# A change to a kernel

A Trainium2 kernel in raw Bass. Each change is traced through the code before it is run; then its result is given, and at the end why.

## The inputs

From the reference program:

~~~python
kernel_name = 'mk_recurrent_d1_jaxref_r8_b968c3'
_drawn_inputs = setup_inputs
def setup_inputs(seed: int=0):
    np.random.seed(seed)
    _w = jnp.asarray
    def _L0_attn_setup():
        import jax, jax.numpy as jnp
        import numpy as np
        H, P, N, DM = (32, 64, 64, 128)
        DI = H * P
        TH = H * (N // 2)
        DPROJ = 2 * DI + 2 * N + H + TH + H
        def _rms(x, w, eps=1e-05):
            return x * jax.lax.rsqrt(jnp.mean(x * x, -1, keepdims=True) + eps) * w
        key = jax.random.key(seed)
        ks = jax.random.split(key, 5)
        return {'u': jax.random.normal(ks[0], (2, 256, DM), jnp.float32), 'in_proj_w': jax.random.normal(ks[1], (DPROJ, DM), jnp.float32) * (1.0 / np.sqrt(DM)), 'dt_bias': jax.random.normal(ks[2], (H,), jnp.float32), 'A_log': jnp.log(jax.random.uniform(ks[3], (H,), jnp.float32, 1.0, 16.0)), 'D': jnp.ones((H,), jnp.float32), 'B_norm_w': jnp.ones((N,), jnp.float32), 'C_norm_w': jnp.ones((N,), jnp.float32), 'B_bias': jnp.ones((H, N), jnp.float32), 'C_bias': jnp.ones((H, N), jnp.float32), 'norm_w': jnp.ones((DI,), jnp.float32), 'out_proj_w': jax.random.normal(ks[4], (DM, DI), jnp.float32) * (1.0 / np.sqrt(DI))}
    _L0_attn_in = _L0_attn_setup()
    def _L0_ffn_setup():
        import jax, jax.numpy as jnp
        import numpy as np
        FP8_E4M3_MAX = 448.0
        def fake_quant_fp8(t):
            amax = jnp.max(jnp.abs(t))
            scale = FP8_E4M3_MAX / jnp.maximum(amax, 1e-12)
            q = (t * scale).astype(jnp.float8_e4m3fn).astype(jnp.float32)
            return q / scale
        key = jax.random.key(seed)
        k1, k2, k3 = jax.random.split(key, 3)
        d_in, d_out = (128, 128)
        x = jax.random.normal(k1, (4, 1024, d_in), dtype=jnp.float32)
        weight = jax.random.normal(k2, (d_out, d_in), dtype=jnp.float32) * (1.0 / np.sqrt(d_in))
        bias = jax.random.normal(k3, (d_out,), dtype=jnp.float32) * 0.01
        return {'x': x, 'weight': weight, 'bias': bias}
    _L0_ffn_in = _L0_ffn_setup()
    _d = {'L0_attn_u': _L0_attn_in['u'], 'L0_attn_in_proj_w': _L0_attn_in['in_proj_w'], 'L0_attn_dt_bias': _L0_attn_in['dt_bias'], 'L0_attn_A_log': _L0_attn_in['A_log'], 'L0_attn_D': _L0_attn_in['D'], 'L0_attn_B_norm_w': _L0_attn_in['B_norm_w'], 'L0_attn_C_norm_w': _L0_attn_in['C_norm_w'], 'L0_attn_B_bias': _L0_attn_in['B_bias'], 'L0_attn_C_bias': _L0_attn_in['C_bias'], 'L0_attn_norm_w': _L0_attn_in['norm_w'], 'L0_attn_out_proj_w': _L0_attn_in['out_proj_w'], 'L0_ffn_weight': _L0_ffn_in['weight'], 'L0_ffn_bias': _L0_ffn_in['bias']}
    _x0 = _d['L0_attn_u']
    _d['L0_attn_u'] = jax.random.normal(jax.random.fold_in(jax.random.key(seed), 1), (4, 1024, 128), dtype=_x0.dtype)
    del _x0
    return _d
def setup_inputs(seed=0):
    import zlib
    import numpy as np
    out = dict(_drawn_inputs(seed))
    spreads = {'L0_attn_D': (1.0, 0.6),
     'L0_attn_B_norm_w': (1.0, 0.6),
     'L0_attn_C_norm_w': (1.0, 0.6),
     'L0_attn_B_bias': (1.0, 0.6),
     'L0_attn_C_bias': (1.0, 0.6),
     'L0_attn_norm_w': (1.0, 0.2)}
    factors = {'L0_ffn_bias': 8.0}
    for name, (base, spread) in spreads.items():
        noise = np.random.default_rng([zlib.crc32(name.encode()), seed]).standard_normal(out[name].shape)
        drawn = base * np.exp(spread * noise) if base else spread * noise
        out[name] = jnp.asarray(drawn.astype(out[name].dtype))
    for name, factor in factors.items():
        out[name] = (out[name] * factor).astype(out[name].dtype)
    return out
~~~

## The kernel

This version passes the check below. Parts that the changes do not touch are left out, as marked.

~~~python
from contextlib import ExitStack
import concourse.bass as bass
from concourse import mybir
F32 = mybir.dt.float32
BF16 = mybir.dt.bfloat16
FP8 = mybir.dt.float8e4
ALU = mybir.AluOpType
ACT = mybir.ActivationFunctionType
AX = mybir.AxisListType
P = 128
H, HD, N, DM = 32, 64, 64, 128
DI = H * HD
BATCH, L = 4, 1024
TOK = BATCH * L
NC = TOK // P
CS = 4
ST = CS * P
NS = TOK // ST
NQ = H // 4
NP = H // 2
SPB = L // ST
# ... lines 22 to 26 left out
TRI = 3
NB3 = (P + TRI - 1) // TRI
MASK_ROWS = 2 * NB3 - 1
# ... lines 30 to 37 stand in the diff
PLACES = ((slice(0, 2), slice(0, 2)), (slice(2, 3), slice(3, 4)), (slice(3, 4), slice(2, 3)))
FP8_MAX = 448.0
def bcast(ap, shape):
    return ap.to_broadcast(shape)
DUP = 16 * 4
def spread(sp, K, p, landed):
    for j in range(2):
        h = 2 * p + j
        for d in range(2):
            r = 64 * j + 32 * d
# ... lines 48 to 54 stand in the diff
        def sem(name):
            return ctx.enter_context(nc.semaphore(name))
        ps = [ctx.enter_context(nc.psum_tensor(f"a_ps{i}", [P, 512], F32)) for i in range(6)]
# ... lines 58 to 62 left out
        xnT = sb("a_xnT", [P, TOK])
        tcT = sb("a_tcT", [P, TOK])
# ... lines 65 to 82 left out
        cumT = sb("a_cumT", [3 * H, TOK], BF16)
        own = sb("a_own", [P, ST], BF16)
        later = sb("a_later", [P, CS, P], BF16)
        earlier = sb("a_earlier", [P, CS, P], BF16)
        s = [s_all[:, i, :] for i in range(4)]
        cum3 = dl[:, 0:NC * 3 * H // 2].bitcast(BF16).rearrange("p (c k) -> p c k", k=3 * H)
        rnd, ang = tcT[:, 5 * ST:6 * ST], dl[:, 3 * ST:4 * ST]
        ones, ident = K["ones"], K["ident"]
        zx_nat = tmp[:].rearrange("p (a m) -> p a m", a=NC)
# ... lines 92 to 97 stand in the diff
        wv = sb("a_wv", [P, 2, P])
        wq = sb("a_wq", [P, P], BF16)
        bias4 = sb("a_bias4", [1, ST])
        half = sb("a_half", [P, ST], FP8)
        xq = sb("a_xq", [P, 2, ST], BF16)
        by_two = lambda a: big[:, a * ST:(a + 2) * ST].rearrange("p (i t) -> p i t", i=2)
        fv, fmag, fgate, small = by_two(0), by_two(2), by_two(4), big[:, 6 * ST:7 * ST]
# ... lines 105 to 108 left out
        masks_stored = sem("a_masks_stored")
# ... lines 110 to 121 left out
        adt_done, lin_t, lin_taken = sem("a_adt_done"), sem("a_lin_t"), sem("a_lin_taken")
        cum_t, after_t, dec_done, tot_t, shift_t = sem("a_cum_t"), sem("a_after_t"), sem("a_dec_done"), sem("a_tot_t"), sem("a_shift_t")
        cut, left = sem("a_cut"), sem("a_left")
        cumT_t, cumT_a, cumT_v = sem("a_cumT_t"), sem("a_cumT_a"), sem("a_cumT_v")
        am_done, am_t, am2_done, sc_t, sc_done = sem("a_am_done"), sem("a_am_t"), sem("a_am2_done"), sem("a_sc_t"), sem("a_sc_done")
        w_scaled, x_scaled, xq_done, g_t, g_done = sem("a_w_scaled"), sem("a_x_scaled"), sem("a_xq_done"), sem("a_g_t"), sem("a_g_done")
# ... lines 128 to 133 stand in the diff
        @block.sync
        def _(sp):
# ... lines 136 to 160 left out
            for i, bias in enumerate((b_bias, c_bias)):
                r = 16 + 32 * i
                sp.dma_start(prm[r:r + 16, :], bias.rearrange("(q a) n -> q (a n)", a=2)).then_inc(prm_loaded, 16)
                src = bias.rearrange("(q a) (f j) -> q a f j", a=2, f=2)
                dst = prm[r + 16:r + 32, :].rearrange("q (a f j) -> q a f j", a=2, f=2)
                for f in range(2):
                    sp.dma_start(dst[:, :, f, :], src[:, :, 1 - f, :]).then_inc(prm_loaded, 16)
            sp.dma_start(stage2[:, 10 * P:11 * P], ffn_w).then_inc(prm_loaded, 16)
            sp.dma_start(wo_nat, w_out).then_inc(wo_loaded, 16)
            def fill(dst, src, n):
                sp.dma_start(dst, bcast(src.unsqueeze(1), [src.shape[0], n, ST])).then_inc(masks_stored, 16)
            four = lambda a: a.rearrange("r c s -> r (c s)")
            pick = K["pick"][:].rearrange("r (n t) -> r n t", t=ST)
            cum = K["cum"][:].rearrange("r b h t -> r (b h) t")
            sp.wait_ge(masks, 1)
            fill(pick[0:MASK_ROWS], four(later[0:MASK_ROWS]), 8)
            fill(pick[MASK_ROWS:OWN_T], own[MASK_ROWS:OWN_T, :], 8)
            fill(pick[OWN_T:OWN_S], own[OWN_T:OWN_S, :], 8)
# ... lines 179 to 185 stand in the diff
            sp.wait_ge(tc_done, BATCH)
            sp.dma_start(tc_d.rearrange("s p t -> p s t"), by_super(tcT)).then_inc(stored[1], 16)
            sp.wait_ge(bcT_out, 8)
            sp.dma_start(bc_d.rearrange("s p t -> p s t"), by_super(tmp)).then_inc(stored[2], 16)
# ... lines 190 to 192 left out
            sp.wait_ge(cumT_a, 2)
            sp.wait_ge(cumT_v, 2)
            for i in range(3):
# ... lines 196 to 205 stand in the diff
            for i in range(3):
                sp.wait_ge(stored[i], 16)
        @block.gpsimd
        def _(pool):
            n = [0]
            def link(ins):
                n[0] += 1
                ins.then_inc(pch, 1)
                pool.wait_ge(pch, n[0])
            def diagonal(tile, base):
                link(nc.gpsimd.affine_select(out=tile, in_=tile, compare_op=ALU.not_equal, fill=1.0, base=base,
                                             pattern=[[-1, P]], channel_multiplier=1))
            link(nc.gpsimd.memset(ident[:], 0.0))
            diagonal(ident[:], 0)
            pool.sem_inc(ident_ready, 1)
            link(nc.gpsimd.memset(ones[:], 1.0))
            link(nc.gpsimd.memset(K["ident_bf"][:], 0.0))
# ... lines 223 to 225 left out
            link(nc.gpsimd.affine_select(out=mats[:, 0, :], in_=ones[:], compare_op=ALU.is_ge, fill=0.0, base=0,
                                         pattern=[[1, P]], channel_multiplier=-1))
            diagonal(mats[:, 1, :], -1)
            diagonal(mats[:, 2, :], P - 1)
            link(nc.gpsimd.affine_select(out=mats[:, 3, :], in_=ones[:], compare_op=ALU.is_ge, fill=0.0, base=-1,
                                         pattern=[[-1, P]], channel_multiplier=1))
# ... lines 232 to 236 left out
            def token(tile, rows, value, base):
                link(nc.gpsimd.affine_select(out=tile[0:rows, 0, :], in_=tile[0:rows, 0, :], compare_op=ALU.not_equal,
                                             fill=value, base=base, pattern=[[1, P]], channel_multiplier=-TRI))
            link(nc.gpsimd.memset(later[0:MASK_ROWS, 0, :], 1.0))
            link(nc.gpsimd.affine_select(out=later[0:MASK_ROWS, 0, :], in_=later[0:MASK_ROWS, 0, :], compare_op=ALU.is_ge,
                                         fill=0.0, base=TRI * (NB3 - 1), pattern=[[1, P]], channel_multiplier=-TRI))
# ... lines 243 to 248 left out
            for tile in (later, earlier):
                link(nc.gpsimd.tensor_copy(tile[0:MASK_ROWS, 1:CS, :], bcast(tile[0:MASK_ROWS, 0:1, :], [MASK_ROWS, CS - 1, P])))
            mine = own[OWN_T:D_ROWS, :].rearrange("r (c s) -> r c s", c=CS)
            link(nc.gpsimd.memset(own[64:P, :], 0.0))
            link(nc.gpsimd.memset(own[OWN_T:D_ROWS, :], -1.0))
            for base, mult in ((-3, 1), (5, -1)):
                link(nc.gpsimd.affine_select(out=mine, in_=mine, compare_op=ALU.is_ge, fill=0.0, base=base,
# ... lines 256 to 266 stand in the diff
        NW = len(weights)
        X_BANK = (4, 5, 0, 1, 2, 3, 4, 5)
        B_BANK = (0, 1, 2, 3, 4, 5, 0, 1)
        @block.tensor
        def _(pe):
            pe.wait_ge(ident_ready, 1)
            pe.wait_ge(first_loaded, 48)
            for g, srcs in enumerate(weights):
# ... lines 275 to 280 left out
                for i, src in enumerate(srcs):
                    r = src.shape[0]
                    last = nc.tensor.transpose(ps[g % 4][:, i * P:i * P + r], src, ident[0:r, 0:r])
# ... lines 284 to 298 left out
            nc.tensor.transpose(ps[0][:, 2 * P:2 * P + H], cbn[:, :], ident[0:H, 0:H]).then_inc(p_t, 1)
# ... lines 300 to 322 left out
            for g in range(4):
                pe.wait_ge(bc_squared, 3 + g)
                pe.wait_ge(bc_copied_v if g % 2 == 0 else bc_copied_a, g // 2 + 2)
                for i in range(4):
                    src = wo_nat[:, (4 * g + i) * P:(4 * g + i + 1) * P]
# ... lines 328 to 335 left out
            nc.tensor.matmul(ps_x[0][:], K["w_th"][:, 0:P], tcT[:, 0:ST], start=True, stop=True).then_inc(u_t, 1)
# ... lines 337 to 359 left out
            nc.tensor.transpose(ps_x[1][0:2, 0:P], am[:], ident[:]).then_inc(am_t, 1)
# ... lines 361 to 369 left out
            pe.wait_ge(lin_taken, 2)
# ... lines 371 to 380 left out
            nc.tensor.matmul(ps[5][:], K["w_th"][:, P:2 * P], tcT[:, 0:ST], start=True, stop=True).then_inc(u_t, 1)
            pe.wait_ge(cut, 4)
            pe.wait_ge(sc_done, 1)
            pe.wait_ge(turned, 1)
            for g in range(4):
                if g >= 2:
                    pe.wait_ge(cumT_a if g % 2 == 0 else cumT_v, 1)
# ... lines 388 to 393 stand in the diff
                if t >= 2:
                    pe.wait_ge(g_done, t - 1)
# ... lines 396 to 402 left out
        def _(dve):
            n = [0]
            def link(ins):
                n[0] += 1
                ins.then_inc(dch, 1)
                dve.wait_ge(dch, n[0])
# ... lines 409 to 443 left out
            nc.vector.tensor_copy(cbs2[:], bcast(cbs[:], [H, P])).then_inc(cbs_done, 1)
# ... lines 445 to 581 left out
        def _(act):
            n = [0]
            def link(ins):
                n[0] += 1
                ins.then_inc(ach, 1)
                act.wait_ge(ach, n[0])
# ... lines 588 to 607 left out
            for g in range(8):
                act.wait_ge(x_t, g + 1)
                nc.scalar.copy(xnT[:, 512 * g:512 * g + 512], ps[X_BANK[g]][:]).then_inc(xT_out, 1)
# ... lines 611 to 613 left out
            nc.scalar.copy(cbT[:], ps[0][:, 2 * P:2 * P + H]).then_inc(p_out, 1)
            act.wait_ge(p_t, 2)
            nc.scalar.copy(rowb[:], ps[1][:, 0:NR]).then_inc(p_out, 1)
            for g in range(4):
                act.wait_ge(dl_t, g + 1)
                nc.scalar.copy(dl[:, 512 * g:512 * g + 512], ps[2 + g][:]).then_inc(dl_out, 1)
            for g in range(8):
                act.wait_ge(bc_t, g + 1)
                nc.scalar.activation(tmp[:, 512 * g:512 * g + 512], ps[B_BANK[g]][:], ACT.Square).then_inc(bc_squared, 1)
                if g % 2 == 1:
                    nc.scalar.copy(big[:, 512 * g:512 * g + 512], ps[B_BANK[g]][:]).then_inc(bc_copied_a, 1)
# ... lines 625 to 643 left out
            nc.scalar.activation(s[1], s[1], ACT.Exp).then_inc(exp_done, 1)
            nc.scalar.activation(s[3].rearrange("p (c h) -> p c h", h=H), negate, ACT.Exp, scale=-1.0).then_inc(exp_done, 1)
# ... lines 646 to 659 left out
            nc.scalar.activation(K["dec"][:], K["kk"][:], ACT.Exp, scale=-1.0).then_inc(inv_done, 1)
            nc.scalar.activation(s[3], s[3], ACT.Exp, scale=-1.0).then_inc(inv_done, 1)
            for g in range(5, 8):
                bc_transposed(g)
            def gate_input(t):
                if t >= 2:
                    act.wait_ge(xq_done, t)
                for dst, f in ((fv, ACT.Copy), (fmag, ACT.Abs)):
                    nc.scalar.activation(dst[:, t % 2, :], xnT[:, t * ST:(t + 1) * ST], f, scale=sc[:, 0:1]).then_inc(x_scaled, 1)
            def sines(i):
                act.wait_ge(turned, i + 1)
# ... lines 671 to 686 left out
            for i in range(2):
                act.wait_ge(cum_t, i + 1)
                nc.scalar.copy(cum3[:, 16 * i:16 * i + 16, 0:H], ps[2 + i][:].rearrange("p (c h) -> p c h", h=H)).then_inc(cut, 1)
            act.wait_ge(after_t, 2)
            for i in range(2):
                last = nc.scalar.activation(K["dec"][:, 512 * i:512 * i + 512], ps[4 + i][:], ACT.Exp)
# ... lines 693 to 698 stand in the diff
            link(nc.scalar.activation(K["dtot"][:], ps[4][:], ACT.Exp))
            act.wait_ge(u_t, 2)
            act.wait_ge(sin_done, 3)
            nc.scalar.activation(rnd, ps[5][:], ACT.Identity, bias=K["cols"][:, 1:2]).then_inc(rounded, 1)
            for g in (0, 2):
                act.wait_ge(cumT_t, g + 1)
# ... lines 705 to 710 stand in the diff
                act.wait_ge(g_t, t + 1)
                if t >= 2:
# ... lines 713 to 719 stand in the diff
        def sem(name):
            return ctx.enter_context(nc.semaphore(name))
# ... lines 722 to 724 left out
        Dp = bank("d")
# ... lines 726 to 730 left out
        xns = sb("xns", [P, 2, ST])
        tcs = sb("tcs", [P, 2, ST])
        bcs = sb("bcs", [P, 2, 4, ST])
        rnd = sb("rnd", [P, ST])
        ang = sb("ang", [P, ST])
        part = sb("part", [P, 4, ST])
        rot = sb("rot", [P, 2, 2, 2, ST])
        eb = sb("eb", [P, 2, ST])
        ce = sb("ce", [P, 2, ST])
        xk = sb("xk", [P, 2, CS, 4 * HD])
        xc = sb("xc", [P, 2, CS, 4 * HD])
        E = sb("E", [P, 2, ST])
        M = sb("M", [P, 4, ST])
        bw = sb("bw", [P, 2, CS, P])
        hs = sb("hs", [P, CS - 1, 2, HD])
        sz = sb("sz", [P, 2, ST])
        yT = sb("yT", [P, 2, ST])
        sq = sb("sq", [P, 2, ST])
        sqa = sb("sqa", [P, ST])
        gate = sb("gate", [P, ST])
        res = sb("res", [P, ST])
        so = sb("so", [P, ST])
        nrm = sb("nrm", [P, 3, CS])
        tch = sb("tch", [P, CS])
# ... lines 755 to 769 stand in the diff
        hch = sem("hch")
        acc_done, ssq_taken = sem("acc_done"), sem("ssq_taken")
# ... lines 772 to 778 left out
        def at(per, t, k):
            return t * per + max(k, 0) + 1
# ... lines 781 to 788 left out
        def live(t, q):
            return t * NQ + q < NS * NQ
        T1, T2, T3, T4, T8 = NQ, 2 * NQ, 3 * NQ, 4 * NQ, 8 * NQ
        @block.sync
        def _(sp):
            def load_cum(t):
                sp.dma_start(K["pick"][OWN_S:D_ROWS, :], cum_d[t].rearrange("c i h s -> (c i) (h s)")).then_inc(cum_loaded, 16)
            def load_rows(t, q):
                buf = q % 2
# ... lines 798 to 804 stand in the diff
                    sp.dma_start(bcs[64 * j:64 * j + 64, t % 2, 0:4:2, :], src).then_inc(bc_loaded, 16)
                    for f in range(2):
                        r = 64 * j + 32 * f
                        sp.dma_start(bcs[r:r + 32, t % 2, 1:4:2, :], src[32 * (1 - f):32 * (2 - f)]).then_inc(bc_loaded, 16)
# ... lines 809 to 813 left out
            def load_finish(t):
# ... lines 815 to 817 left out
                sp.dma_start(gate[:], gate_d[t]).then_inc(gate_loaded, 16)
                sp.dma_start(by_chunk(res), u_v[t]).then_inc(res_loaded, 16)
            def store(t):
                sp.wait_ge(o_ready, t + 1)
                sp.dma_start(o_v[t], by_chunk(res)).then_inc(o_stored, 16)
# ... lines 823 to 832 stand in the diff
            for t in range(NS):
                more = t + 1 < NS
                for q in range(NQ):
# ... lines 836 to 838 left out
                    if q == 2 and more:
                        sp.wait_ge(u_ready, at(T1, t, 0))
                        sp.dma_start(tcs[:, (t + 1) % 2, :], tc_d[t + 1]).then_inc(tc_loaded, 16)
                        sp.wait_ge(x_ready, at(T2, t, 0))
                        sp.wait_ge(z_ready, at(T2, t, 0))
                        sp.dma_start(xns[:, (t + 1) % 2, :], xn_d[t + 1]).then_inc(xn_loaded, 16)
                    if q == 2 and t > 0:
                        store(t - 1)
                    if q == 4:
                        load_finish(t)
# ... lines 849 to 856 stand in the diff
            sp.wait_ge(tc_loaded, 16 * NS)
            sp.wait_ge(xn_loaded, 16 * NS)
            sp.wait_ge(cum_loaded, 16 * NS)
# ... lines 860 to 873 stand in the diff
                nc.tensor.matmul(R[0][:], w, tcs[:, (t + q // NQ) % 2, :], start=True, stop=True).then_inc(u_ready, 1)
            def x_by_token(t, q, i):
                for c in range(2):
                    last = nc.tensor.matmul(R[i][:, 256 * c:256 * c + 256], xns[:, (t + q // NQ) % 2, (2 * i + c) * P:(2 * i + c + 1) * P],
                                            K["w_zx"][:, DI + (q % NQ) * 256:DI + (q % NQ) * 256 + 256], start=True, stop=True)
                last.then_inc(x_ready, 1)
            def b_by_token(q, p):
                for c in range(CS):
# ... lines 882 to 899 stand in the diff
                for c in range(CS):
                    k = slice(c * P, c * P + P)
                    for j in range(2):
# ... lines 903 to 905 left out
                        if c == CS - 1:
                            last.then_inc(s_ready, 1)
            def project(t, q, chunks):
                if q == 0 and chunks[0] == 0:
                    pe.wait_ge(acc_done, at(1, t, 0))
                    nc.tensor.matmul(Op[:], K["zeros_bf"][0:MASK_ROWS, :], K["cum"][0:MASK_ROWS, 0, 0, :], start=True, stop=False, skip_group_check=True)
                pe.wait_ge(yt_ready, at(T2, t, 2 * q + 2))
# ... lines 913 to 918 left out
                if chunks[-1] == CS - 1:
                    last.then_inc(out_ready, 1)
# ... lines 921 to 923 left out
            pe.wait_ge(rot_ready, at(T4, 0, 4))
            for p in range(2):
                pe.wait_ge(xk_ready, at(T2, 0, p + 1))
# ... lines 927 to 931 left out
            for t in range(NS):
                for q in range(NQ):
# ... lines 934 to 936 left out
                    pe.wait_ge(bw_ready, at(T2, t, 2 * q + 1))
# ... lines 938 to 943 left out
                    pe.wait_ge(bw_ready, at(T2, t, 2 * q + 2))
# ... lines 945 to 951 left out
                    last.then_inc(st_ready, 1)
# ... lines 953 to 955 left out
                    if live(t, q + 1):
                        if q == NQ - 1:
                            pe.wait_ge(xn_loaded, (t + 2) * 16)
# ... lines 959 to 968 stand in the diff
                    if q > 0:
                        project(t, q - 1, (2, 3))
                    for p in range(2):
                        if live(t, q + 1):
                            pe.wait_ge(xk_ready, at(T2, t, 2 * q + 2 + p + 1))
                        w = K["w_zx"][:, (2 * q + p) * P:(2 * q + p + 1) * P]
                        nc.tensor.matmul(R[p][:], w, xns[:, t % 2, :], start=True, stop=True).then_inc(z_ready, 1)
                    for p in range(2):
                        pe.wait_ge(m_ready, at(T4, t, 4 * q + 2 * p + 2))
                        pe.wait_ge(yt_ready, at(T2, t, 2 * q - 1 + p))
                        for c in range(CS):
                            nc.tensor.matmul(Yp[p][:, c * P:c * P + P], xc[:, par, c, 128 * p:128 * p + 128], K["ident"][:],
# ... lines 981 to 987 left out
                    pe.wait_ge(ce_ready, at(T2, t, 2 * q + 2))
                    for c in range(1 if begins(t) else 0, CS):
                        k = slice(c * P, c * P + P)
                        for p in range(2):
# ... lines 992 to 996 left out
                            if c == CS - 1:
                                last.then_inc(y_ready, 1)
                    if not live(t, q + 1):
                        continue
                    for p in range(2):
                        pe.wait_ge(rot_ready, at(T4, t, 4 * (q + 1) + p + 1))
                        pe.wait_ge(sz_ready, at(T2, t, 2 * q + p + 1))
# ... lines 1004 to 1010 left out
                pe.wait_ge(sqa_ready, at(T2, t, T2))
                pe.wait_ge(e_ready, at(T4, t, T4 + 2 if live(t, NQ) else T4))
# ... lines 1013 to 1015 left out
                last.then_inc(ssq_ready, 1)
        @block.vector
        def _(dve):
            dve.sem_inc(turned, 3)
            for s in (bw_ready, m_ready, xk_ready, hch, part_ready, yt_ready, ssq_taken):
                dve.sem_inc(s, 1)
            def angles(t, q):
                dve.wait_ge(rounded, at(T1, t, q + 1))
                dve.wait_ge(sin_ready, at(T3, t, 3 * q))
                nc.vector.scalar_tensor_tensor(out=ang[:], in0=rnd[:], scalar=MAGIC, in1=R[0][:],
                                               op0=ALU.subtract, op1=ALU.subtract).then_inc(turned, 1)
            def x_scaled(t, q, tt, i):
                dve.wait_ge(x_ready, at(T2, t, 2 * q + i + 1))
                dve.wait_ge(y_ready, at(T2, t, 2 * q - 2))
# ... lines 1030 to 1036 left out
            def rotation(t, q, p, w, f):
# ... lines 1038 to 1040 left out
                if w == 0 and f == 0:
                    dve.wait_ge(dup[p], t * (DUP * NQ) + DUP * (q + 1))
                    if q % NQ == 0 and p == 0:
                        dve.wait_ge(bc_loaded, (t + (q // NQ + 1)) * BC_LOADS)
                if f == 0:
                    dve.wait_ge(rot_ready, at(T4, t, 4 * q + k - 1))
                nc.vector.scalar_tensor_tensor(out=part[:, 2 * p + f, :], in0=bcs[:, (t + q // NQ) % 2, 2 * w + f, :], scalar=col,
                                               in1=trig[:, p, 1 - f, :], op0=ALU.add, op1=ALU.mult).then_inc(part_ready, 1)
            def b_decayed(t, q, tt):
                dve.wait_ge(st_ready, at(T1, t, q))
                for p in range(2):
                    dve.wait_ge(bt_ready, at(T2, t, 2 * q + p + 1))
                    v = K["dec"][:, tt * (CS * H):(tt + 1) * (CS * H)].rearrange("p (c h) -> p c h", h=H)
                    v = v[:, :, 4 * (q % NQ) + 2 * p:4 * (q % NQ) + 2 * p + 2].unsqueeze(3)
                    nc.vector.tensor_tensor(bw[:, p, :, :].rearrange("p c (j n) -> p c j n", j=2),
                                            R[p][:].rearrange("p (c j n) -> p c j n", c=CS, j=2),
                                            bcast(v, [P, CS, 2, N]), ALU.mult).then_inc(bw_ready, 1)
            def scores(t, q, h):
                dve.wait_ge(e_ready, at(T4, t, 4 * q + h + 1))
                dve.wait_ge(s_ready, at(T4, t, 4 * q + h + 1))
                dve.wait_ge(y_ready, at(T2, t, 2 * q - 1 + h // 2))
                nc.vector.tensor_tensor(M[:, h, :], Sp[h % 2][:], E[:, h % 2, :], ALU.mult).then_inc(m_ready, 1)
            def norm_start(t):
                dve.wait_ge(ssq_ready, at(1, t, 1))
                dve.wait_ge(norm_ready, t)
                nc.vector.tensor_scalar(nrm[:, 0, :], Dp[:, 0:CS], 1.0 / DI, EPS, ALU.mult, ALU.add).then_inc(ssq_taken, 1)
# ... lines 1067 to 1079 left out
            for t in range(NS):
                def state(t, q, c):
                    into = 1
                    if c == 0:
                        dve.wait_ge(y_ready, at(T2, t, 2 * q))
                        dve.wait_ge(st_ready, at(T1, t, q + 1))
                        if begins(t):
                            nc.vector.tensor_copy(hs[:, 0, :, :].rearrange("n p d -> n (p d)"), R[1][:, 0:2 * HD]).then_inc(hch, 2)
# ... lines 1088 to 1093 left out
                    for p in range(2):
                        src = before(t, q, c, p)
# ... lines 1096 to 1099 left out
                for q in range(NQ):
# ... lines 1101 to 1121 left out
                    for p in range(2):
                        dve.wait_ge(sz_ready, at(T2, t, 2 * q + p + 1))
                        dve.wait_ge(y_ready, at(T2, t, 2 * q + p + 1))
                        dve.wait_ge(out_ready, at(T1, t, q))
                        dve.wait_ge(sq_ready, at(T2, t, 2 * q))
                        nc.vector.tensor_tensor(yT[:, p, :], Yp[p][:], sz[:, p, :], ALU.mult).then_inc(yt_ready, 1)
                    if live(t, q + 1):
                        b_decayed(t, q + 1, tn)
                    if live(t, q + 1):
                        scores(t, q + 1, 0)
                        scores(t, q + 1, 1)
            norm_start(NS - 1)
            norm_seeded(NS - 1)
            dve.wait_ge(acc_done, at(1, NS, 0))
            dve.wait_ge(gate_loaded, 16 * NS)
            nc.vector.tensor_tensor(so[:], so[:], gate[:], ALU.mult).then_inc(gated, 1)
            dve.wait_ge(gated, NS)
            dve.wait_ge(res_loaded, 16 * NS)
            nc.vector.tensor_tensor(res[:], so[:], res[:], ALU.add).then_inc(o_ready, 1)
        @block.scalar
        def _(act):
# ... lines 1143 to 1149 stand in the diff
                act.wait_ge(sin_ready, at(T3, t, 3 * q))
                nc.scalar.activation(rnd[:], R[0][:], ACT.Identity, bias=K["cols"][:, 1:2]).then_inc(rounded, 1)
            def sines(t, q):
                act.wait_ge(turned, at(T1, t, q + 1))
                nc.scalar.activation(rnd[:], ang[:], ACT.Abs).then_inc(absd, 1)
                for p in range(2):
                    act.wait_ge(dup[p], t * (DUP * NQ) + DUP * q)
# ... lines 1157 to 1160 left out
            def decays(t, q, h):
                act.wait_ge(d_ready, at(T4, t, 4 * q + h + 1))
                act.wait_ge(m_ready, at(T4, t, 4 * q + h - 1))
                nc.scalar.activation(E[:, h % 2, :], Dp[:], ACT.Exp).then_inc(e_ready, 1)
            def squares(t, q, p):
                act.wait_ge(yt_ready, at(T2, t, 2 * q + p + 1))
                act.wait_ge(sqa_ready, at(T2, t, 2 * q - 1 + p))
                nc.scalar.activation(sq[:, p, :], yT[:, p, :], ACT.Square).then_inc(sq_ready, 1)
# ... lines 1169 to 1172 left out
            def normalised(t):
                act.wait_ge(out_ready, at(T1, t, T1))
# ... lines 1175 to 1178 left out
                last.then_inc(acc_done, 1)
            decays(0, 0, 0)
            decays(0, 0, 1)
            for t in range(NS):
                for q in range(NQ):
                    if live(t, q + 2):
# ... lines 1185 to 1194 stand in the diff
                        act.wait_ge(z_ready, at(T2, t, 2 * q + p + 1))
                        act.wait_ge(yt_ready, at(T2, t, 2 * q - 1 + p))
                        nc.scalar.activation(sz[:, p, :], R[p][:], ACT.Silu).then_inc(sz_ready, 1)
                    if live(t, q + 2):
                        sines(t, q + 2)
                    if live(t, q + 1):
                        decays(t, q + 1, 0)
                    squares(t, q, 0)
                    if live(t, q + 1):
# ... lines 1204 to 1207 left out
            root(NS - 1)
            normalised(NS - 1)
        @block.gpsimd
        def _(pool):
            for s in (rot_ready, ce_ready, sqa_ready):
                pool.sem_inc(s, 1)
            def sums(t, q, k):
                w, p = k // 2, k % 2
                pool.wait_ge(part_ready, at(T8, t, 8 * q + 2 * k + 2))
                pool.wait_ge(y_ready, at(T2, t, 2 * q - 2))
# ... lines 1218 to 1225 stand in the diff
            def norm_refined(t):
                r, v = nrm[:, 1, :], nrm[:, 0, :]
                pool.wait_ge(norm_seed, t + 1)
# ... lines 1229 to 1235 left out
            def finished(t):
                pool.wait_ge(acc_done, at(1, t, 1))
# ... lines 1238 to 1244 left out
            for t in range(NS):
                for q in range(NQ):
# ... lines 1247 to 1254 left out
                    if q == 0:
                        pool.wait_ge(sq_ready, at(T2, t, 2))
                        nc.gpsimd.tensor_tensor(sqa[:], sq[:, 0, :], sq[:, 1, :], ALU.add).then_inc(sqa_ready, 1)
                        pool.wait_ge(sqa_ready, at(T2, t, 1))
                        pool.sem_inc(sqa_ready, 1)
                        continue
                    for p in range(2):
                        pool.wait_ge(sq_ready, at(T2, t, 2 * q + p + 1))
                        pool.wait_ge(sqa_ready, at(T2, t, 2 * q + p))
# ... lines 1264 to 1266 left out
            norm_refined(NS - 1)
def program(nc, dram, out):
    scratch = [nc.dram_tensor(n, [NS, P, ST], F32, kind="Internal").ap() for n in ("xn_t", "tc_t", "bc_t")]
    scratch.append(nc.dram_tensor("cum_parts", [NS, CS, 3, H, P], BF16, kind="Internal").ap())
# ... lines 1271 to 1283 stand in the diff
        units(nc, K, dram[0], scratch, cum_stored, out)
NAMES = ["u", "in_proj_w", "dt_bias", "A_log", "D", "B_norm_w", "C_norm_w", "B_bias", "C_bias", "norm_w", "out_proj_w"]
def kernel(**inputs):
# ... lines 1287 to 1291 left out
    for name in ["L0_attn_" + n for n in NAMES] + ["L0_ffn_weight", "L0_ffn_bias"]:
        a = np.ascontiguousarray(inputs[name])
        arrays["in_" + name] = a
        dram.append(nc.dram_tensor("in_" + name, a.shape, mybir.dt.from_np(a.dtype), kind="ExternalInput").ap())
    out = nc.dram_tensor("out", (BATCH, L, DM), F32, kind="ExternalOutput").ap()
    program(nc, dram, out)
    return run(nc, [arrays], core_ids=[0]).results[0]["out"]
~~~

## The check

Each version is built for the chip and then run in the instruction-level simulator with its race detector on. The run must end, and the outputs must be finite and agree with the reference within bounds. A version can fail by a data race, a semaphore race, a deadlock, NaN or inf, wrong values, a read of memory that it has not written, or a refusal by the build. The simulator fills memory that was never written with NaN and refuses most reads of bytes that still belong to an earlier tile. The race detector takes semaphore waits and drains, with what follows from them, as order. Queue order serves between TensorE's matmuls and transposes, except in the row-tile case below; on another engine it does not order a compute instruction's write after an earlier compute instruction's read, whatever the distance. It also counts as data races, when nothing orders them, two engines on one PSUM bank and 32-partition quadrant, reads included; two matmuls from different row tiles of one tiling mode into one bank and quadrant; and two Pool instructions in which different Q7 cores both read or both write the same 16 partitions, the cores being counted from each operand's start partition. A wait on an engine's compute instruction covers its earlier compute instructions. Most reads of SBUF or PSUM bytes last written under another tensor's name are refused, padding included.

## Change 1, to the kernel above

~~~diff
--- before.py
+++ after.py
@@ -30,8 +30,6 @@
 OWN_T = 96
 OWN_S = OWN_T + 3
 D_ROWS = OWN_S + 3 * CS
-ODD_T = 123
-ROW_ROWS = ODD_T + 3
 FAR = 2.0 ** 100
 STEP = 2.0 ** 80
 NEAR = 2.0 ** -40
@@ -48,7 +46,7 @@
             sp.dma_start(K["trig"][r:r + 32, p, :, :], K["tri"][32 * h:32 * h + 32, d:3:2 - d, :]).then_inc(landed, 16)
 def prepare(nc, K, dram, scratch, cum_stored):
     u, w_in, dt_bias, a_log, d_skip, b_norm, c_norm, b_bias, c_bias, norm_w, w_out, ffn_w, ffn_b = dram
-    xn_d, tc_d, bc_d, cum_d, cumt_d, gate_d = scratch
+    xn_d, tc_d, bc_d, cum_d, cumt_d, gate_d, ecum_d = scratch
     with ExitStack() as ctx:
         def sb(name, shape, dt=F32):
             return ctx.enter_context(nc.sbuf_tensor(name, shape, dt))
@@ -92,6 +90,7 @@
         wo_nat = s_all[:, 0:2, :].rearrange("p i k -> p (i k)")
         pr = tcT[:, ST:ST + NC * N].rearrange("p (c n) -> p c n", n=N)
         gam = tcT[:, 3 * NC * H:4 * NC * H]
+        ecum, ecumT = tcT[:, ST:3 * ST], tcT[:, 3 * ST:5 * ST]
         NB = L // P
         w_ffn = sb("a_w_ffn", [P, P])
         am, am2, sc = sb("a_am", [P, 2]), sb("a_am2", [2, 3]), sb("a_sc", [P, 7])
@@ -128,6 +127,7 @@
         pr_done = sem("a_pr_done")
         u_t, rounded, turned, absd, sin_done = sem("a_u_t"), sem("a_rounded"), sem("a_turned"), sem("a_absd"), sem("a_sin_done")
         dup_stored = sem("a_dup_stored")
+        ecum_done, ecum_t, ecumT_out = sem("a_ecum_done"), sem("a_ecum_t"), sem("a_ecumT_out")
         gate_stored = [sem("a_gate_stored0"), sem("a_gate_stored1")]
         stored = [sem("a_xn_stored"), sem("a_tc_stored"), sem("a_bc_stored")]
         block = ctx.enter_context(nc.Block())
@@ -179,7 +179,6 @@
             fill(cum[0:MASK_ROWS], four(earlier[0:MASK_ROWS]), 8)
             fill(cum[MASK_ROWS:OWN_T], own[MASK_ROWS:OWN_T, :], 8)
             fill(cum[OWN_S:D_ROWS], own[OWN_S:D_ROWS, :], 8)
-            fill(cum[D_ROWS:P], own[D_ROWS:P, :], 8)
             by_super = lambda a: a[:].rearrange("p (s t) -> p s t", s=NS)
             sp.wait_ge(xT_out, 8)
             sp.dma_start(xn_d.rearrange("s p t -> p s t"), by_super(xnT)).then_inc(stored[0], 16)
@@ -196,10 +195,14 @@
                 sp.dma_start(cum_d.rearrange("t c i h s -> i h (t c) s")[i],
                              cumT[H * i:H * i + H, :].rearrange("h (x s) -> h x s", s=P)).then_inc(cum_stored, 16)
             sp.dma_start(cumt_d.rearrange("i h t -> (i h) t"), cumT[:]).then_inc(cum_stored, 16)
+            sp.wait_ge(ecumT_out, 2)
+            for c in range(CS):
+                sp.dma_start(ecum_d.rearrange("h (g c s) -> c h g s", c=CS, s=P)[c],
+                             ecumT[H * c:H * c + H, :].rearrange("h (g s) -> h g s", s=P)).then_inc(cum_stored, 16)
             for t in range(NS):
                 sp.wait_ge(g_done, t + 1)
                 sp.dma_start(gate_d[t], fgate[:, t % 2, :]).then_inc(gate_stored[t % 2], 16)
-            sp.wait_ge(masks_stored, 16 * 7)
+            sp.wait_ge(masks_stored, 16 * 6)
             sp.wait_ge(dup_stored, 2 * DUP)
             for i in range(2):
                 sp.wait_ge(gate_stored[i], 16 * NS // 2)
@@ -256,11 +259,6 @@
                                              pattern=[[-3 * mult, CS], [0, P]], channel_multiplier=mult))
             link(nc.gpsimd.memset(own[OWN_T:OWN_S, :], 1.0))
             pool.sem_inc(masks, 1)
-            link(nc.gpsimd.memset(K["row_sel"][:], 0.0))
-            sel = K["row_sel"][OWN_T:P, :].rearrange("r (j n) -> r j n", j=2)
-            for i in range(3):
-                link(nc.gpsimd.affine_select(out=sel, in_=sel, compare_op=ALU.not_equal, fill=1.0, base=-i,
-                                             pattern=[[OWN_T - ODD_T, 2], [0, HD]], channel_multiplier=1))
         weights = [[stage2[:, 0:P], stage2[0:2 * H, 9 * P:10 * P]]]
         weights += [[zx_nat[:, 4 * g + i, :] for i in range(4)] for g in range(8)]
         weights += [[stage2[:, (1 + 4 * g + i) * P:(2 + 4 * g + i) * P] for i in range(4)] for g in range(2)]
@@ -388,6 +386,13 @@
                 for i in range(8):
                     last = nc.tensor.transpose(ps_bf[g % 2][0:3 * H, i, :], cum3[:, 8 * g + i, :], K["ident_bf"][:])
                 last.then_inc(cumT_t, 1)
+            pe.wait_ge(ecum_done, 2)
+            pe.wait_ge(cumT_a, 2)
+            pe.wait_ge(turned, 2)
+            for i in range(2):
+                for j in range(4):
+                    last = nc.tensor.transpose(ps[4 + i][:, j * P:j * P + P], ecum[:, (4 * i + j) * P:(4 * i + j + 1) * P], ident[:])
+                last.then_inc(ecum_t, 1)
             pe.wait_ge(left, 2)
             for t in range(NS):
                 b = ps[2 + t % 2]
@@ -693,6 +698,8 @@
             last.then_inc(dec_done, 1)
             act.wait_ge(left, 2)
             nc.scalar.copy(cum3[:, :, H:2 * H], c0).then_inc(cut, 1)
+            for i in range(2):
+                nc.scalar.activation(ecum[:, 512 * i:512 * i + 512], ps[2 + i][:], ACT.Exp).then_inc(ecum_done, 1)
             act.wait_ge(left, 3)
             nc.scalar.copy(cum3[:, :, 2 * H:3 * H], c0).then_inc(cut, 1)
             act.wait_ge(tot_t, 1)
@@ -705,6 +712,9 @@
                 nc.scalar.copy(cumT[:, 1024 * g:1024 * g + 1024],
                                ps_bf[0][0:3 * H].rearrange("p c t -> p (c t)")).then_inc(cumT_a, 1)
             sines(1)
+            for i in range(2):
+                act.wait_ge(ecum_t, i + 1)
+                nc.scalar.copy(ecumT[:, 512 * i:512 * i + 512], ps[4 + i][:]).then_inc(ecumT_out, 1)
             for t in range(NS):
                 if t + 2 < NS:
                     gate_input(t + 2)
@@ -713,7 +723,7 @@
                     act.wait_ge(gate_stored[t % 2], 16 * (t // 2))
                 nc.scalar.activation(fgate[:, t % 2, :], ps[2 + t % 2][:], ACT.Silu, scale=sc[:, 5:6]).then_inc(g_done, 1)
 def units(nc, K, u, scratch, cum_stored, out):
-    xn_d, tc_d, bc_d, cum_d, cumt_d, gate_d = scratch
+    xn_d, tc_d, bc_d, cum_d, cumt_d, gate_d, ecum_d = scratch
     with ExitStack() as ctx:
         def sb(name, shape, dt=F32):
             return ctx.enter_context(nc.sbuf_tensor(name, shape, dt))
@@ -755,15 +765,16 @@
         tc_loaded, xn_loaded, bc_loaded = sem("tc_loaded"), sem("xn_loaded"), sem("bc_loaded")
         cum_loaded = sem("cum_loaded")
         rows_loaded = [sem("rows_loaded0"), sem("rows_loaded1")]
+        eb_loaded = sem("eb_loaded")
         dup = [sem("dup0"), sem("dup1")]
-        u_ready, bt_ready, x_ready, eb_ready = sem("u_ready"), sem("bt_ready"), sem("x_ready"), sem("eb_ready")
+        u_ready, bt_ready, x_ready = sem("u_ready"), sem("bt_ready"), sem("x_ready")
         st_ready, z_ready, out_ready, ssq_ready = sem("st_ready"), sem("z_ready"), sem("out_ready"), sem("ssq_ready")
         d_ready, s_ready, y_ready = sem("d_ready"), sem("s_ready"), sem("y_ready")
         e_ready, m_ready = sem("e_ready"), sem("m_ready")
         rounded, turned, absd = sem("rounded"), sem("turned"), sem("absd")
         sin_ready = sem("sin_ready")
         part_ready, rot_ready = sem("part_ready"), sem("rot_ready")
-        ebs_ready, ce_ready = sem("ebs_ready"), sem("ce_ready")
+        ce_ready = sem("ce_ready")
         xk_ready, bw_ready = sem("xk_ready"), sem("bw_ready")
         sz_ready, yt_ready, sq_ready = sem("sz_ready"), sem("yt_ready"), sem("sq_ready")
         sqa_ready = sem("sqa_ready")
@@ -798,7 +809,12 @@
                 t, q = t + q // NQ, q % NQ
                 src = cumt_d[:, 4 * q:4 * q + 4, t * ST:t * ST + ST]
                 sp.dma_start(K["cum"][OWN_T:OWN_S, buf], src).then_inc(rows_loaded[buf], 16)
-                sp.dma_start(K["cum"][ODD_T:ROW_ROWS, buf, 0:4:2], src[:, 1:4:2]).then_inc(rows_loaded[buf], 16)
+            def load_eb(t, q):
+                sp.wait_ge(ce_ready, at(T2, t, 2 * q))
+                t, q = t + q // NQ, q % NQ
+                for j in range(2):
+                    src = ecum_d[4 * q + j:4 * q + 4:2, t * ST:t * ST + ST]
+                    sp.dma_start(eb[64 * j:64 * j + 64], bcast(src.unsqueeze(0), [64, 2, ST])).then_inc(eb_loaded, 16)
             def load_bc(t):
                 src = bc_d[t].rearrange("(i n) t -> n i t", i=2)
                 for j in range(2):
@@ -823,10 +839,11 @@
             load_bc(0)
             sp.dma_start(xns[:, 0, :], xn_d[0]).then_inc(xn_loaded, 16)
             sp.dma_start(tcs[:, 0, :], tc_d[0]).then_inc(tc_loaded, 16)
-            sp.wait_ge(cum_stored, 64)
+            sp.wait_ge(cum_stored, 16 * (4 + CS))
             load_cum(0)
             load_rows(0, 0)
             load_rows(0, 1)
+            load_eb(0, 0)
             for p in range(2):
                 sp.sem_inc(dup[p], DUP)
             spread_next(0, 1)
@@ -849,8 +866,10 @@
                     if q == NQ - 1 and more:
                         sp.wait_ge(d_ready, at(T4, t, T4))
                         load_cum(t + 1)
+                    if live(t, q + 1):
+                        load_eb(t, q + 1)
                     if live(t, q + 2):
-                        sp.wait_ge(eb_ready, at(T2, t, 2 * q + 2))
+                        sp.wait_ge(d_ready, at(T4, t, 4 * q + 4))
                         load_rows(t, q + 2)
                         spread_next(t, q + 2)
             store(NS - 1)
@@ -860,14 +879,15 @@
             sp.wait_ge(bc_loaded, BC_LOADS * NS)
             for p in range(2):
                 sp.wait_ge(dup[p], DUP * NS * NQ)
-                sp.wait_ge(rows_loaded[p], 32 * NS * NQ // 2)
+                sp.wait_ge(rows_loaded[p], 16 * NS * NQ // 2)
+            sp.wait_ge(eb_loaded, 32 * NS * NQ)
             sp.wait_ge(gate_loaded, 16 * NS)
             sp.wait_ge(res_loaded, 16 * NS)
             sp.wait_ge(o_stored, 16 * NS)
         @block.tensor
         def _(pe):
             pe.sem_inc(u_ready, 3)
-            for s in (bt_ready, x_ready, eb_ready, st_ready, z_ready, out_ready, ssq_ready, d_ready, s_ready, y_ready):
+            for s in (bt_ready, x_ready, st_ready, z_ready, out_ready, ssq_ready, d_ready, s_ready, y_ready):
                 pe.sem_inc(s, 1)
             def angles(t, q):
                 w = K["w_th"][:, (q % NQ) * P:(q % NQ + 1) * P]
@@ -882,18 +902,12 @@
                     last = nc.tensor.transpose(R[p][:, c * P:c * P + P], rot[:, q % 2, p, 0, c * P:c * P + P], K["ident"][:])
                 last.then_inc(bt_ready, 1)
             def exponents(t, q, h):
-                pe.wait_ge(ebs_ready, at(T2, t, 2 * q))
                 pe.wait_ge(e_ready, at(T4, t, 4 * q + h))
                 head = 4 * (q % NQ) + h
                 if h == 0:
-                    pe.wait_ge(rows_loaded[q % 2], 32 * ((t * NQ + q) // 2 + 1))
+                    pe.wait_ge(rows_loaded[q % 2], 16 * ((t * NQ + q) // 2 + 1))
                 nc.tensor.matmul(Dp[:], K["pick"][:, head * P:head * P + P], K["cum"][0:D_ROWS, q % 2, h, :],
                                  start=True, stop=True).then_inc(d_ready, 1)
-            def row_exponents(t, q, p):
-                pe.wait_ge(e_ready, at(T4, t, 4 * q + 4))
-                pe.wait_ge(ebs_ready, at(T2, t, 2 * q + p))
-                nc.tensor.matmul(Dp[:], K["row_sel"][0:ROW_ROWS, :], K["cum"][0:ROW_ROWS, q % 2, 2 * p, :],
-                                 start=True, stop=True).then_inc(eb_ready, 1)
             def scores(t, q, p):
                 pe.wait_ge(m_ready, at(T4, t, 4 * q + 2 * p))
                 pe.wait_ge(rot_ready, at(T4, t, 4 * q + 3 + p))
@@ -959,10 +973,8 @@
                         if live(t, q + 2):
                             pe.wait_ge(turned, at(T1, t, q + 3))
                         x_by_token(t, q + 1, 0)
-                    row_exponents(t, q, 0)
                     if q > 0:
                         project(t, q - 1, (0, 1))
-                    row_exponents(t, q, 1)
                     pe.wait_ge(hch, at(T8, t, 8 * q + 8))
                     if live(t, q + 1):
                         x_by_token(t, q + 1, 1)
@@ -1143,7 +1155,7 @@
             act.sem_inc(rounded, 3)
             act.sem_inc(sin_ready, 7)
             act.sem_inc(absd, 3)
-            for s in (e_ready, ebs_ready, sz_ready, sq_ready, acc_done):
+            for s in (e_ready, sz_ready, sq_ready, acc_done):
                 act.sem_inc(s, 1)
             def rounding(t, q):
                 act.wait_ge(u_ready, at(T1, t, q + 1))
@@ -1185,10 +1197,6 @@
                         rounding(t, q + 2)
                     decays(t, q, 2)
                     decays(t, q, 3)
-                    for p in range(2):
-                        act.wait_ge(eb_ready, at(T2, t, 2 * q + p + 1))
-                        act.wait_ge(ce_ready, at(T2, t, 2 * q - 1 + p))
-                        nc.scalar.activation(eb[:, p, :], Dp[:], ACT.Exp).then_inc(ebs_ready, 1)
                     if q == 0 and t > 0:
                         root(t - 1)
                     for p in range(2):
@@ -1218,8 +1226,8 @@
                 nc.gpsimd.tensor_tensor(rot[:, q % 2, p, w, :], part[:, 2 * p, :], part[:, 2 * p + 1, :],
                                         ALU.add).then_inc(rot_ready, 1)
             def c_decayed(t, q):
+                pool.wait_ge(eb_loaded, 32 * (t * NQ + q + 1))
                 for p in range(2):
-                    pool.wait_ge(ebs_ready, at(T2, t, 2 * q + p + 1))
                     pool.wait_ge(rot_ready, at(T4, t, 4 * q + 4))
                     pool.wait_ge(y_ready, at(T2, t, 2 * q - 1 + p))
                     nc.gpsimd.tensor_tensor(ce[:, p, :], rot[:, q % 2, p, 1, :], eb[:, p, :], ALU.mult).then_inc(ce_ready, 1)
@@ -1271,13 +1279,13 @@
     gate_d = nc.dram_tensor("gate_rows", [NS, P, ST], F32, kind="Internal").ap()
     scratch.append(nc.dram_tensor("cum_rows", [3, H, TOK], BF16, kind="Internal").ap())
     scratch.append(gate_d)
+    scratch.append(nc.dram_tensor("ecum_rows", [H, TOK], F32, kind="Internal").ap())
     with ExitStack() as ctx:
         shapes = dict(ident=[P, P], ones=[P, P], w_zx=[P, 2 * DI], w_th=[P, H * 32], w_o=[P, DI], prmT=[P, 80],
                       cols=[P, 2], carry=[P, 2, NP, HD], trig=[P, 2, 2, ST], tri=[P, 3, ST], kk=[P, NC * H], cc=[P, NC * H],
                       dec=[P, NC * H], dtot=[P, NC * NP])
         K = {n: ctx.enter_context(nc.sbuf_tensor("k_" + n, s, F32)) for n, s in shapes.items()}
-        for n, s in dict(ident_bf=[P, P], zeros_bf=[P, P], pick=[D_ROWS, H * P], cum=[P, 2, 4, ST],
-                          row_sel=[P, P]).items():
+        for n, s in dict(ident_bf=[P, P], zeros_bf=[P, P], pick=[D_ROWS, H * P], cum=[D_ROWS, 2, 4, ST]).items():
             K[n] = ctx.enter_context(nc.sbuf_tensor("k_" + n, s, BF16))
         cum_stored = ctx.enter_context(nc.semaphore("cum_stored"))
         prepare(nc, K, dram, scratch, cum_stored)
~~~

### Trace

1. Hunks in order.
 - Constants ODD_T and ROW_ROWS go.
 - `prepare` gains DRAM `ecum_d`, with `ecum` = tcT columns 512:1536, `ecumT` = 1536:2560 and three semaphores.
 - SP drops the fill of cum rows 111:128, adds four ecum_d stores on cum_stored, and waits for 16*6 on masks.
 - Pool drops row_sel.
 - PE adds eight transposes into ps[4] and ps[5].
 - ACT adds two Exp from ps[2], ps[3] and two copies from ps[4], ps[5].
 - `units`: eb_loaded replaces eb_ready and ebs_ready. load_rows issues one DMA, and load_eb is new. cum_stored is waited at 16*(4+CS). load_rows is now gated by d_ready.
 - PE and ACT lose row_exponents and its Exp. Pool waits on eb_loaded. K["cum"] shrinks to D_ROWS partitions.

2. Constants. NB3 = 43, MASK_ROWS = 85, OWN_S = 99, D_ROWS = 111. Three pick fills and three cum fills remain, which gives 6*16. The remaining printed users of cum stop at 111 or below. K shrinks, so no space sum is needed.

3. Layout of the new values. ps[2+i] is (c h) with 16 chunks of 32 heads. Block g = 4i+j of ecum is chunks 4g..4g+3. Transposed, partition 32c+h and column 128g+s hold token (4g+c)*128+s. The store `"h (g c s) -> c h g s"` at [c] takes [32, 8, 128] from `ecumT[H * c:H * c + H, :]`. These match. The removed path summed the three bf16 parts of the same cum and took Exp, so sign and meaning agree.

4. load_eb: source heads 4q+j and 4q+j+2, broadcast to [64, 2, ST] in eb[64j:64j+64]. That is head 2p+j on half j, as row_sel gave. The values are right.

5. ps[2], ps[3]: could the new Exp share a bank with DVE? It stands after `act.wait_ge(left, 2)`, and the following copy reads c0. The DVE lines for left are not printed. Before the gate matmuls into ps[2+t%2], PE waits cut 4 and ecum_done 2, both behind the Exps. The hidden PE lines 371-380 are not guessed at.

6. ps[4], ps[5]: ps[5] is read by ACT for rnd, then by DVE for turned 2. `pe.wait_ge(turned, 2)` orders the DVE read, and `pe.wait_ge(cumT_a, 2)` covers ACT's rnd and dtot. The fp32 transposes use the fp32 ident. ACT copies each bank only after ecum_t i+1. PE issues all four cumT groups before waiting cumT_a 2, so no cycle forms.

7. tcT reuse: `pr` is tcT 512:2560, the very columns of ecum and ecumT. rnd starts at 2560 and gam at 3072, outside them. The readers of pr and the wait on stored[1] are in left-out lines; nothing printed shows a late read.

8. Semaphore counts in units. cum_stored: three cum_d, one cumt_d and four ecum_d stores make 128 = 16*(4+4). rows_loaded: one DMA per unit, 16*(u//2+1). eb_loaded: two per unit. For unit 0 Pool waits 32, for unit 1 64, and the end total is 32*64 = 2048. load_eb(t, q+1) waits ce_ready at 2q+3 (with the seed), that is, both products of unit q, so the eb overwrite is ordered. At q = 7 the wait is 16t+17 and the source becomes t+1, 0.

9. Dp after the removal: exponents h waits e_ready 4q+h+1, which counts the seed and every earlier E. The next rows go into cum after d_ready 4q+5, all four matmuls of unit q. c_decayed(t, q) needs eb_loaded of its own unit, issued one iteration earlier, so SP's wait on ce_ready makes no loop. The removed ACT wait on ce_ready guarded only eb; sz and sq keep yt_ready and sqa_ready.

10. Lifetime of ecumT as a DMA source. The four ecum_d stores read prepare's SBUF and count only into cum_stored. At the end of its prepare block SP waits masks_stored, dup_stored, gate_stored and `stored[i]`. None of these is cum_stored, and the Trainium skill's DMA page says completion is not FIFO per issuing engine. After the ExitStack closes, a_tcT's bytes go to units' tensors. Who waits cum_stored before writing them?

11. The only wait is SP's `sp.wait_ge(cum_stored, 16 * (4 + CS))` in units, placed after the loads of bcs, xns and tcs. Rotation is behind it through the dup increments and E through the loaded rows. `rounding` is not: ACT writes rnd after u_ready, and PE's angle matmul needs tcs, which SP loads before the cum_stored wait. ang follows rnd by DVE, equally free of it.

12. Offsets. In printed order prepare has xnT 0-16 KiB, then tcT 16-32 KiB, so ecumT is 22-26 KiB. Units has xns 0-4, tcs 4-8, bcs 8-24, rnd 24-26, ang 26-28 KiB. ecumT columns 2048:2560 then lie exactly under rnd. The left-out lines 58-62 and 726-730 could shift either list; a small shift of tcT puts ecumT under ang instead.

13. Did the older deferred wait have the same exposure? Its source, cumT, stands after tcT and many more tensors (the wide tmp, big, s_all and dl are named too). This puts it well above rnd and ang, likely among tensors written late. Moving the source into tcT brings it low, beneath early tensors. The wait was not moved with it.

14. Weighing: indices, counts and PSUM ordering close in the printed lines. The open access is the ecum_d store reading ecumT against units' first write of rnd or ang, with no semaphore between them. Next in risk is pr under ecum. The forecast is a data race, subject to the unprinted allocations and to what the block's end orders.

Verdict before the run: it fails with a data race (chance of passing: 42 in 100).

### Result

The version passed the check. It also gave the right result on a Trainium2 chip.

## Why change 1 passed

A near version failed with a data race:

~~~text
PsumBankConflict: PSUM bank conflict (core 0): Activation READ(a_ps2) and the earlier DVE READ(a_ps2) both use PSUM bank 2, partitions 0-31, and nothing orders them: the earlier instruction is DVE instruction #88 and engine Activation is only synchronized with DVE instructions through #86.
Prior Instruction I-855 : DVE TensorTensor wait:S[a_cut]>=1 out=[dt.float32@a_s_set:[[4096, 128], [1, 512]]] in=[dt.float32@a_ps2_set:[[512, 128], [1, 512]], dt.bfloat16@a_dl_set:[[4096, 128], [96, 16], [1, 32]]] op=AluOpType.subtract  update:S[a_left]++1
[cut]
~~~

From that version to this one:

~~~diff
--- before.py
+++ after.py
@@ -697,9 +697,8 @@
                 last = nc.scalar.activation(K["dec"][:, 512 * i:512 * i + 512], ps[4 + i][:], ACT.Exp)
             last.then_inc(dec_done, 1)
-            act.wait_ge(lin_taken, 1)
+            act.wait_ge(left, 2)
+            nc.scalar.copy(cum3[:, :, H:2 * H], c0).then_inc(cut, 1)
             for i in range(2):
                 nc.scalar.activation(ecum[:, 512 * i:512 * i + 512], ps[2 + i][:], ACT.Exp).then_inc(ecum_done, 1)
-            act.wait_ge(left, 2)
-            nc.scalar.copy(cum3[:, :, H:2 * H], c0).then_inc(cut, 1)
             act.wait_ge(left, 3)
             nc.scalar.copy(cum3[:, :, 2 * H:3 * H], c0).then_inc(cut, 1)
~~~

The easiest place to break was the pair of new `ACT.Exp` reads of `ps[2 + i]`, the banks that DVE also reads to form the second part of the cumulative sum. In the near version they stood after `act.wait_ge(lin_taken, 1)` and before `act.wait_ge(left, 2)`. The message names the pair: ACT READ(a_ps2) and DVE instruction #88, a subtract of a_dl from a_ps2 whose completion does `update:S[a_left]++1`. ACT was synchronized only through #86.

Here `act.wait_ge(left, 2)` and the `c0` copy come first. ACT therefore starts the Exps after two `left` increments, #88's among them; that the other is the matching ps[3] subtract is likely, its line being unprinted.

The rule is in the stated check and in the PSUM page of the Trainium skill: two engines in one bank and 32-partition quadrant must be ordered, two reads included. The page measured ScalarE-read with VectorE-read raising the collision on the chip. The near version on a chip is not run.

Later writers are held too: PE waits `ecum_done, 2` before its new transposes, which precede the gate matmuls into `ps[2 + t % 2]`. In `units`, the `eb` overwrite is held by `ce_ready` at 2q+3 and its use by `eb_loaded`.

The trace in hindsight. The forecast was wrong. Step 11 said `rounding` is not behind the `cum_stored` wait because PE's angle matmul needs only tcs. It assumed ACT could reach `rounding` first.

ACT issues `decays(0, 0, 0)` and `decays(0, 0, 1)` before its loop. The first waits `d_ready` at 2; the seed gives 1, so the first `exponents` must finish. That needs `rows_loaded`, whose load SP issues after `cum_stored` reaches 128. `rounded` and `u_ready` are seeded with 3, so the first `rounding` is for unit 2, inside the loop. The write of rnd, and the ang write behind `rounded`, thus follow the ecum_d stores whatever the offsets. Steps 10 to 14 found no race.

Step 5 asked the deciding question and quoted `left, 2`, but did not close it. The counts in steps 2, 8 and 9 hold.

To carry over. When a change adds an ACT read of a PSUM bank that DVE also reads, find the wait covering DVE's last read. Before calling a reused SBUF range unprotected, follow the writing engine's own earlier waits, with seeded semaphore values, back to the DMA wait.
